# A change to a kernel

A Trainium2 kernel in raw Bass. Each change is traced through the code before it is run; then its result is given, and at the end why.

## The inputs

The reference program's inputs, by name, type and shape:

~~~text
x: float32 [2, 2048, 512]
ctx_1024: float32 [2, 128, 512]
mask_1xSxS2_ff0: float32 [1, 2048, 128]
L0_xattn_kernel_q: float32 [1, 1, 512, 512]
L0_xattn_kernel_k: float32 [1, 1, 512, 512]
L0_xattn_kernel_v: float32 [1, 1, 512, 512]
L0_xattn_bias_q: float32 [512]
L0_xattn_bias_k: float32 [512]
L0_xattn_bias_v: float32 [512]
L0_ffn_weight: float32 [512, 512]
L0_ffn_bias: float32 [512]
L1_xattn_W: float32 [512, 1024]
L1_xattn_b: float32 [512]
L1_ffn_Wg: float32 [512, 16]
L1_ffn_bg: float32 [16]
L1_ffn_w1: float32 [16, 512, 512]
L1_ffn_b1: float32 [16, 1]
L1_ffn_w2: float32 [16, 512, 512]
L1_ffn_b2: float32 [16, 1]
L1_ffn_w3: float32 [16, 512, 512]
L1_ffn_b3: float32 [16, 1]
~~~

## The kernel

This version passes the check below. Parts that the changes do not touch are left out, as marked.

~~~python
from collections import namedtuple
from contextlib import ExitStack
import numpy as np
import concourse.bass as bass
from concourse import mybir
F32 = mybir.dt.float32
F32R = mybir.dt.float32r
FP8 = mybir.dt.float8e4
U32 = mybir.dt.uint32
ALU = mybir.AluOpType
ACT = mybir.ActivationFunctionType
AX_X = mybir.AxisListType.X
P = 128
QBLK = 32
FP6_MAX = 7.5
FP6_TO_FP8 = 64.0
SCALE_FLOOR = 1e-30
LN_EPS = 1e-5
LOWEST = -3.0e38
def build(nc, io):
    B, S, D = io.x.shape
    KEYS = io.mask_t.shape[0]
    E = io.wg.shape[1]
    TOP = P
    C = D // P
    GRP = 4
    GT = GRP * P
    N = B * S // P
    G = N // GRP
    GB = G // B
    NB = D // QBLK
    SEG = G * E
    ROWS = B * E
    CB = B * KEYS
    assert D == 512 and KEYS == P and SEG == P and C == GRP and S % GT == 0
    ctx = ExitStack()
    sem_names = """
        c_ident c_misc c_ctx c_vbias c_late c_wq c_wk c_wv c_wf c_wc1 c_wc2
        a_set d_set g_set p_set d_chain g_chain
        p_av p_t1 p_t2 p_t3 p_t4 p_q p_f p_c p_s p_l
        d_x1 d_st1 d_st2 d_st3 d_st4 d_lo1 d_lo2 d_lo3 d_lo4 d_x2 d_x3 d_xs d_q8 d_amax d_s d_shi
        a_xn1 a_xc a_xn3 a_xn4 a_hi1 a_hi2 a_hi3 a_hi4 a_q a_s a_l
        g_r1 g_r2 g_r3 g_r4 g_x1b g_xd g_qlo g_x2b g_slo
        k_top k_cand k_exp k_tr k_out k_pos a_soft
        a_w d_w g_w p_tok a_thi d_tlo a_h d_hhi g_hlo p_h p_y d_y
    """.split()
    sm = namedtuple("Semaphores", sem_names)(*[ctx.enter_context(nc.semaphore(n)) for n in sem_names])
    XR = 10
    RAW = 3
    WR = 5
    sem_x = [ctx.enter_context(nc.semaphore(f"x_in{i}")) for i in range(XR)]
    sem_mask = [ctx.enter_context(nc.semaphore(f"mask_in{i}")) for i in range(2)]
    sem_seg = [ctx.enter_context(nc.semaphore(f"logits_out{i}")) for i in range(2)]
    sem_bn = [ctx.enter_context(nc.semaphore(f"sums{i}")) for i in range(4)]
    sem_x3 = [ctx.enter_context(nc.semaphore(f"x3_out{i}")) for i in range(2)]
    sem_xn4 = [ctx.enter_context(nc.semaphore(f"xn4_out{i}")) for i in range(2)]
    sem_raw = [ctx.enter_context(nc.semaphore(f"raw_in{i}")) for i in range(RAW)]
    sem_tok = [[ctx.enter_context(nc.semaphore(f"tok_in{i}{b}")) for b in range(B)] for i in range(2)]
    sem_add = [ctx.enter_context(nc.semaphore(f"added{b}")) for b in range(B)]
    top = [-(-nc.sbuf_base // 64) * 64]
    def place(name, shape, dt=F32, at=None):
        size = int(np.prod(shape[1:])) * mybir.dt.size(dt)
        off = top[0] if at is None else at
        if at is None:
            top[0] = off + -(-size // 32) * 32
        return nc.alloc_sbuf_tensor_at(name, shape, dt, offset=off)
    ident = place("ident", [P, P])
    segbase = place("segbase", [P, 1])
    bq = place("bq", [P, C])
    bk = place("bk", [P, C])
    bg = place("bg", [E, 1])
    eps_exp = place("minus_half", [P, 1])
    fbias = place("ffn_bias", [P, D])
    cbias = place("mix_bias", [P, B, D])
    at_seg = top[0]
    seg = place("seg_logits", [P, GT])
    b1 = place("b1", [P, E])
# ... lines 78 to 89 left out
    wg_h, wg_l = place("wg_h", [P, C, E], F32R), place("wg_l", [P, C, E], F32R)
    ids = place("ids", [P, ROWS], U32)
    vals = place("vals", [P, ROWS])
    phase_base = top[0]
    wq_h, wq_l = place("wq_h", [P, C, D], F32R), place("wq_l", [P, C, D], F32R)
# ... lines 95 to 119 left out
    xd_h, xd_l = place("xdT_h", [P, C, P], F32R), place("xdT_l", [P, C, P], F32R)
    at_cd = top[0]
    x2 = [place(f"x2_{i}", [P, D]) for i in range(2)]
    xn3 = place("xn3", [P, D])
    x3_h, x3_l = place("x3T_h", [P, C, P], F32R), place("x3T_l", [P, C, P], F32R)
    x3 = [place(f"x3_{i}", [P, D]) for i in range(2)]
    xn4 = [place(f"xn4_{i}", [P, D]) for i in range(2)]
    assert top[0] <= nc.sbuf_usable_end, (top[0], nc.sbuf_usable_end)
    KB = 1024
    stage = [place(f"stage{i}", [P, C, D], at=at)
             for i, at in enumerate((at_cd, at_cd + 8 * KB, at_wc, at_wc + 8 * KB))]
    vbias = place("v_bias", [P, D], at=at_cd + 16 * KB)
    ctx_raw = place("ctx_raw", [P, C, CB], at=at_ab)
    ctx_h = place("ctx_h", [P, C, CB], F32R, at=at_ab + 4 * KB)
    ctx_l = place("ctx_l", [P, C, CB], F32R, at=at_ab + 8 * KB)
    cm_h = place("ctx_mean_h", [P, C * B, P], F32R, at=at_ab + 4 * KB)
    cm_l = place("ctx_mean_l", [P, C * B, P], F32R, at=at_ab + 8 * KB)
    tw_h = place("setup_w_h", [P, C, D], F32R, at=at_x4)
    tw_l = place("setup_w_l", [P, C, D], F32R, at=at_x4 + 8 * KB)
    wv_h = place("wv_h", [P, C, D], F32R, at=at_wf)
    wv_l = place("wv_l", [P, C, D], F32R, at=at_wf + 8 * KB)
    wf8 = place("ffn_w_fp8", [P, C * D], FP8, at=at_lt)
    wstat = [place(f"ffn_w_stat{i}", [P, C * NB], at=at_seg + 256 * i) for i in range(3)]
    cmean = place("ctx_mean", [P, C * B], at=at_seg + KB)
    top[0] = phase_base
    left = [place(f"left{i}", [P, GT]) for i in range(3)]
    exps = place("exps", [P, GT])
    pos = place("pos", [P, TOP], U32)
    pack = place("pack", [P, 2 * TOP + 1])
    negm = place("negm", [P, 1])
    cand = place("cand", [ROWS, GB, 2 * TOP + 1])
    lv = [place(f"list_v{i}", [ROWS, 2 * TOP]) for i in range(2)]
    li = [place(f"list_i{i}", [ROWS, 2 * TOP]) for i in range(2)]
    ge = place("ge", [ROWS, TOP * 2])
    dif = place("dif", [ROWS, TOP * 2])
    top_v, top_i = place("top_v", [ROWS, TOP]), place("top_i", [ROWS, TOP])
    gmax = place("gmax", [ROWS, 4])
    eg = place("eg", [ROWS, GB])
    es = place("es", [ROWS, GB])
    w_raw = [place(f"w_raw{i}", [P, C, D]) for i in range(RAW)]
    w_h = [place(f"w_h{i}", [P, C, D], F32R) for i in range(WR)]
    w_l = [place(f"w_l{i}", [P, C, D], F32R) for i in range(WR)]
    tok = [place(f"tok{i}", [P, B, D]) for i in range(2)]
    tok_h, tok_l = place("tokT_h", [P, C, B * P], F32R), place("tokT_l", [P, C, B * P], F32R)
    h32 = [place(f"h32_{i}", [P, 2 * B * P]) for i in range(2)]
    h_h = [place(f"hT_h{i}", [P, C, B * P], F32R) for i in range(2)]
    h_l = [place(f"hT_l{i}", [P, C, B * P], F32R) for i in range(2)]
    y = [[place(f"y{i}{b}", [P, D]) for b in range(B)] for i in range(2)]
    assert top[0] <= nc.sbuf_usable_end, (top[0], nc.sbuf_usable_end)
    def banks(*names):
        return [ctx.enter_context(nc.psum_tensor(n, [P, GT], F32)) for n in names]
    ps = banks(*[f"bank{i}" for i in range(8)])
    ps_ta, ps_tb, ps_q, ps_av, ps_f, ps_c, ps_s = ps[0], ps[1], ps[2:4], ps[4], ps[5], ps[6], ps[7]
    ps_wf = (ps_ta, ps_av, ps_f, ps_c)
    ps_tok, ps_hid, ps_y = ps[0:2], ps[2:6], ps[6:8]
    def chunked(w):
        return w.rearrange("(c p) n -> p c n", p=P)
    def rows_on_all(v, n):
        return v.rearrange("(a n) -> a n", a=1).to_broadcast([P, n])
    def link(eng, ins, sem, chain):
        chain[0] += 1
        ins.then_inc(sem, 1)
        eng.wait_ge(sem, chain[0])
    def three_passes(pe, out, pairs):
        last = None
        n = 0
        for a_h, a_l, b_h, b_l in pairs:
            for a, b in ((a_h, b_h), (a_h, b_l), (a_l, b_h)):
                last = pe.matmul(out, a, b, start=(n == 0), stop=(n == 3 * len(pairs) - 1))
                n += 1
        return last
    def four_transposes(pe, bank, src):
        for c in range(C):
            last = pe.transpose(bank[:, c * P:(c + 1) * P], src[:, c * P:(c + 1) * P], ident[:, :])
        return last
    def blocks(t):
        return t.rearrange("p (n k) -> p n k", k=QBLK)
    def spread(s, n):
        return s.unsqueeze(2).to_broadcast([P, n, QBLK])
    def in4(bank):
        return bank[:, :].rearrange("p (c t) -> p c t", c=C)
    def batch(k):
        return k // (N // B)
    def cols(j):
        return slice((j % GRP) * P, (j % GRP + 1) * P)
    LAST = N + 3
    def valid(j):
        return 0 <= j < N
    def q_units(k):
        n = k + GRP + 1
        return (n // GRP, n % GRP, n) if 0 <= n < N else None
    def scores_of(k):
        g = (k + 1) // GRP
        return g if (k + 1) % GRP == 0 and 0 <= g < G else None
    def logits_of(k):
        g = (k - 6) // GRP
        return g if (k - 6) % GRP == 0 and 0 <= g < G else None
    def counts(order):
        at = {what: n + 1 for n, what in enumerate(order.split())}
        at["all"] = len(order.split())
        return at
    A = counts("wq ctx wk wv k k wc2 cm wf wf wf wf wc1")
    V = counts("wq ctx wk wg mean k k wf8 v v wf wf wf wf cm wc2 bias bias")
    T = counts("k k v v wf wf wf wf mix mix")
    GS = counts("half wv wf wc1")
# ... lines 225 to 228 left out
    when = {w: i for i, w in enumerate(order)}
    on_pool = [i < 4 or i % 3 == 2 for i in range(len(order))]
    lo_count = [sum(1 for n in range(i + 1) if on_pool[n] == on_pool[i]) for i in range(len(order))]
    AHEAD = 3
    def lo_done(eng, i):
        eng.wait_ge(sm.g_w if on_pool[i] else sm.d_w, lo_count[i])
    def phase1_over(eng):
        eng.wait_ge(sm.p_c, N)
        eng.wait_ge(sm.p_l, G)
        eng.wait_ge(sm.d_x3, N)
        eng.wait_ge(sm.a_l, G)
        for s in range(2):
            eng.wait_ge(sem_x3[s], 16 * (N // 2))
            eng.wait_ge(sem_xn4[s], 16 * (N // 2))
            eng.wait_ge(sem_seg[s], 16 * (G // 2))
    def setup_over(eng):
        eng.wait_ge(sm.a_set, A["all"])
        eng.wait_ge(sm.d_set, V["all"])
        eng.wait_ge(sm.p_set, T["all"])
    def w1_split(eng):
        eng.wait_ge(sm.g_set, GS["all"])
    def used(eng, i):
        e, layer = order[i]
        if layer == 2:
            eng.wait_ge(sm.p_y, B * (e + 1))
        else:
            eng.wait_ge(sm.p_h, 4 * e + 2 * layer + 2)
    block = ctx.enter_context(nc.Block())
    @block.sync
    def _(sp):
        def load_x(j):
            if j >= XR:
                sp.wait_ge(sm.d_x1, j - XR + 1)
            sp.dma_start(x_in[j % XR][:, :], x_tiles[j]).then_inc(sem_x[j % XR], 16)
        def load_mask(g):
            if g >= 2:
                sp.wait_ge(sm.d_s, g - 1)
            s = (g % GB) * GT
            sp.dma_start(mask[g % 2][:, :], io.mask_t[:, s:s + GT]).then_inc(sem_mask[g % 2], 16)
# ... lines 268 to 270 left out
        load_x(0)
        sp.dma_start(ident[:, :], io.ident).then_inc(sm.c_ident, 16)
        load_x(1)
        sp.dma_start(stage[0][:, :, :], chunked(io.wq)).then_inc(sm.c_wq, 16)
# ... lines 275 to 322 left out
        def load_raw(i):
            e, layer = order[i]
            if i >= RAW:
                sp.wait_ge(sm.a_w, i - RAW + 1)
                lo_done(sp, i - RAW)
            sp.dma_start(w_raw[i % RAW][:, :, :], chunked(io.w[layer][e])).then_inc(sem_raw[i % RAW], 16)
        phase1_over(sp)
        for i in range(RAW):
            load_raw(i)
        sp.wait_ge(sm.k_top, 1)
        sp.wait_ge(sm.a_soft, 1)
        sp.dma_start(cand[:, :, :], pack[:, :]).then_inc(sm.k_cand, 16)
        for i in range(RAW, len(order)):
            load_raw(i)
    @block.tensor
    def _(pe):
        def keep_warm(n, w, bank):
            for _ in range(n):
                pe.matmul(bank[:, :], w[:, 0, 0:P], w[:, 0, :], start=True, stop=True)
        def t1(j):
            pe.wait_ge(sm.a_xn1, j + 1)
            if j == 0:
                pe.wait_ge(sm.c_ident, 16)
            if j >= 10:
                pe.wait_ge(sm.d_lo2, j - 9)
            elif j >= 1:
                pe.wait_ge(sm.d_lo1, j)
            four_transposes(pe, ps_tb, xn1).then_inc(sm.p_t1, 1)
        def t4(j):
            pe.wait_ge(sm.a_xn4, j + 1)
            pe.wait_ge(sm.d_lo3, min(j + 2, N))
            if j >= 1:
                pe.wait_ge(sm.d_lo4, j)
            four_transposes(pe, ps_ta, xn4[j % 2]).then_inc(sm.p_t4, 1)
        def t2(j):
            pe.wait_ge(sm.g_xd, j + 1)
            pe.wait_ge(sm.d_lo1, min(j + 10, N))
            if j >= 1:
                pe.wait_ge(sm.d_lo2, j)
            four_transposes(pe, ps_tb, xd).then_inc(sm.p_t2, 1)
        def t3(j):
            pe.wait_ge(sm.a_xn3, j + 1)
            if j >= 2:
                pe.wait_ge(sm.d_lo4, j - 1)
            elif j >= 1:
                pe.wait_ge(sm.d_lo3, j)
            four_transposes(pe, ps_ta, xn3).then_inc(sm.p_t3, 1)
        def q_chunk(g, c, n):
            if n == 0:
                pe.wait_ge(sm.a_set, A["wq"])
                pe.wait_ge(sm.d_set, V["wq"])
            pe.wait_ge(sm.d_lo1, GRP * (g + 1))
            if n >= 2:
                pe.wait_ge(sm.a_q, n - 1)
            xh, xl = xT1[g % 2]
            e = slice(c * P, (c + 1) * P)
            three_passes(pe, ps_q[n % 2][:, :], [(wq_h[:, d, e], wq_l[:, d, e], xh[:, d, :], xl[:, d, :])
                                                 for d in range(C)]).then_inc(sm.p_q, 1)
        def scores(g):
            b = g // GB
            pe.wait_ge(sm.g_qlo, GRP * (g + 1))
            if g == 0:
                pe.wait_ge(sm.d_set, V["v"])
            pe.wait_ge(sm.a_s, g)
            pe.wait_ge(sm.a_l, max(0, g - 1))
            keys = slice(b * KEYS, (b + 1) * KEYS)
            three_passes(pe, ps_s[:, :], [(k_h[:, c, keys], k_l[:, c, keys], q_h[:, c, :], q_l[:, c, :])
                                          for c in range(C)]).then_inc(sm.p_s, 1)
        def attend(j):
            g, b = j // GRP, batch(j)
            pe.wait_ge(sm.g_slo, g + 1)
            pe.wait_ge(sm.d_x1, j)
            three_passes(pe, ps_av[:, :], [(s_h[:, cols(j)], s_l[:, cols(j)], v_h[:, b, :], v_l[:, b, :])])\
                .then_inc(sm.p_av, 1)
        def ffn(j):
            pe.wait_ge(sm.d_lo2, j + 1)
            pe.wait_ge(sm.d_x2, j)
            three_passes(pe, ps_f[:, :], [(xd_h[:, d, :], xd_l[:, d, :], wf_h[:, d, :], wf_l[:, d, :])
                                          for d in range(C)]).then_inc(sm.p_f, 1)
        def mix(j):
            pe.wait_ge(sm.d_lo3, j + 1)
            pe.wait_ge(sm.d_x3, j)
            three_passes(pe, ps_c[:, :], [(x3_h[:, d, :], x3_l[:, d, :], wc_h[:, d, :], wc_l[:, d, :])
                                          for d in range(C)]).then_inc(sm.p_c, 1)
        def logits(g):
            pe.wait_ge(sm.d_lo4, GRP * (g + 1))
            pe.wait_ge(sm.a_s, min(g + 2, G))
            pe.wait_ge(sm.a_l, g)
            three_passes(pe, ps_s[0:E, :], [(wg_h[:, d, :], wg_l[:, d, :], x4_h[:, d, :], x4_l[:, d, :])
                                            for d in range(C)]).then_inc(sm.p_l, 1)
        def keys():
            pe.wait_ge(sm.a_set, A["wk"])
            pe.wait_ge(sm.d_set, V["wk"])
            for c in range(C):
                e = slice(c * P, (c + 1) * P)
                out = (ps_av, ps_f)[c // 2][:, (c % 2) * CB:(c % 2 + 1) * CB]
                last = three_passes(pe, out, [(tw_h[:, d, e], tw_l[:, d, e], ctx_h[:, d, :], ctx_l[:, d, :])
                                              for d in range(C)])
                if c % 2:
                    last.then_inc(sm.p_set, 1)
        def values():
            pe.wait_ge(sm.a_set, A["wv"])
            pe.wait_ge(sm.g_set, GS["wv"])
            for b in range(B):
                keys = slice(b * KEYS, (b + 1) * KEYS)
                three_passes(pe, (ps_c, ps_s)[b][:, :],
                             [(ctx_h[:, d, keys], ctx_l[:, d, keys], wv_h[:, d, :], wv_l[:, d, :])
                              for d in range(C)]).then_inc(sm.p_set, 1)
        def ffn_weights():
            pe.wait_ge(sm.g_set, GS["wf"])
            pe.wait_ge(sm.d_set, V["v"])
            for kc in range(C):
                for oc in range(C):
                    last = pe.transpose(ps_wf[kc][:, oc * P:(oc + 1) * P],
                                        stage[3][:, oc, kc * P:(kc + 1) * P], ident[:, :])
                last.then_inc(sm.p_set, 1)
        def mean_mix():
            pe.wait_ge(sm.a_set, A["wc2"])
            pe.wait_ge(sm.d_set, V["wc2"])
            for b in range(B):
                three_passes(pe, (ps_av, ps_f)[b][:, :],
                             [(cm_h[:, d * B + b, :], cm_l[:, d * B + b, :], tw_h[:, d, :], tw_l[:, d, :])
                              for d in range(C)]).then_inc(sm.p_set, 1)
# ... lines 446 to 462 left out
        t1(8)
        mean_mix()
        setup_over(pe)
        attend(0)
        for k in range(LAST + 1):
            if k == 1:
                w1_split(pe)
            if valid(k - 2):
                t3(k - 2)
            if valid(k - 1):
                ffn(k - 1)
            if valid(k + 9):
                t1(k + 9)
            if scores_of(k) is not None:
                scores(scores_of(k))
            if q_units(k):
                q_chunk(*q_units(k))
            if valid(k - 3):
                if not q_units(k):
                    pe.wait_ge(sm.a_q, N)
                    keep_warm(8 if valid(k) else 12, wq_h, ps_q[0])
                t4(k - 3)
            if valid(k):
                t2(k)
            if valid(k + 1):
                attend(k + 1)
            if valid(k - 2):
                mix(k - 2)
            if logits_of(k) is not None:
                if not valid(k):
                    keep_warm(6, wq_h, ps_q[0])
                logits(logits_of(k))
        phase1_over(pe)
        pe.wait_ge(sm.k_out, 1)
        pe.transpose(ps[0][:, 0:ROWS], top_v[:, :], ident[0:ROWS, 0:ROWS]).then_inc(sm.k_tr, 1)
        pe.wait_ge(sm.k_out, 2)
        pe.transpose(ps[1][:, 0:ROWS], top_i[:, :], ident[0:ROWS, 0:ROWS]).then_inc(sm.k_tr, 1)
        def tokens(e):
            for b in range(B):
                pe.wait_ge(sem_tok[e % 2][b], 16 * (e // 2 + 1))
                if e == 0:
                    pe.wait_ge(sm.k_pos, 2)
                else:
                    pe.wait_ge(sm.d_tlo, B * (e - 1) + b + 1)
                four_transposes(pe, ps_tok[b], tok[e % 2][:, b, :]).then_inc(sm.p_tok, 1)
        def weights(i):
            pe.wait_ge(sm.a_w, i + 1)
            lo_done(pe, i)
            return w_h[i % WR], w_l[i % WR]
        def hidden(e, layer):
            i = when[(e, layer)]
            wh, wl = weights(i)
            if layer == 0:
                pe.wait_ge(sm.d_tlo, B * (e + 1))
                xh, xl = tok_h, tok_l
            else:
                pe.wait_ge(sm.g_hlo, 4 * e + 2)
                xh, xl = h_h[0], h_l[0]
            for pair in range(2):
                n = 4 * e + 2 * layer + pair
                if n >= 4:
                    pe.wait_ge(sm.a_h, n - 3)
                for o in range(2):
                    c = 2 * pair + o
                    f = slice(c * P, (c + 1) * P)
                    last = three_passes(pe, ps_hid[n % 4][:, o * B * P:(o + 1) * B * P],
                                        [(wh[:, d, f], wl[:, d, f], xh[:, d, :], xl[:, d, :]) for d in range(C)])
                last.then_inc(sm.p_h, 1)
        def outputs(e):
            i = when[(e, 2)]
            wh, wl = weights(i)
            pe.wait_ge(sm.g_hlo, 4 * e + 4)
            for b in range(B):
                n = B * e + b
                if e >= 1:
                    pe.wait_ge(sm.d_y, n - 1)
                t = slice(b * P, (b + 1) * P)
                three_passes(pe, ps_y[b][:, :], [(h_h[1][:, d, t], h_l[1][:, d, t], wh[:, d, :], wl[:, d, :])
                                                 for d in range(C)]).then_inc(sm.p_y, 1)
        wh, _ = weights(0)
        pe.wait_ge(sm.k_pos, 2)
        keep_warm(9, wh, ps_y[0])
        tokens(0)
# ... lines 546 to 559 left out
    def _(act):
        def norm(which, j, src, dst, sem, g_sem):
            act.wait_ge(g_sem, j + 1)
            r = rstd[which]
            n = j % slots[which]
            act.activation(dst[:, :], src[:, :], ACT.Identity, bias=r[:, n, 2:3], scale=r[:, n, 1:2])\
                .then_inc(sem, 1)
        def hi(sem, dst, src):
            act.activation(dst, src, ACT.Copy).then_inc(sem, 1)
        def setup(what):
# ... lines 570 to 578 left out
            if what == "k":
                act.wait_ge(sm.c_misc, CONSTS)
                kt = s32[:, :].rearrange("p (a t) -> p a t", a=2)
                for c in range(C):
                    act.wait_ge(sm.p_set, T["k"] - 1 + c // 2)
                    if c == 2:
                        act.wait_ge(sm.d_set, V["k"] - 1)
                    ins = act.activation(kt[:, c % 2, :], (ps_av, ps_f)[c // 2][:, (c % 2) * CB:(c % 2 + 1) * CB],
                                         ACT.Relu, bias=bk[:, c:c + 1])
                    if c % 2:
                        ins.then_inc(sm.a_set, 1)
            if what == "wv":
                act.wait_ge(sm.c_wv, 16)
# ... lines 592 to 608 left out
        def norm1(j):
            act.wait_ge(sm.p_t1, j)
            norm(0, j, x_in[j % XR], xn1, sm.a_xn1, sm.g_r1)
        def hi1(j):
            act.wait_ge(sm.p_t1, j + 1)
            act.wait_ge(sm.p_q, max(0, GRP * (j // GRP - 1)))
            hi(sm.a_hi1, xT1[j // GRP % 2][0][:, :, cols(j)], in4(ps_tb))
        def q_relu(g, c, n):
            if n == 0:
                act.wait_ge(sm.c_misc, CONSTS)
            act.wait_ge(sm.p_q, n + 1)
            if n >= 2:
                act.wait_ge(sm.g_qlo, n - 1)
            act.activation(q32[n % 2][:, :], ps_q[n % 2][:, :], ACT.Relu, bias=bq[:, c:c + 1])
            act.wait_ge(sm.p_s, g)
            act.activation(q_h[:, c, :], ps_q[n % 2][:, :], ACT.Relu, bias=bq[:, c:c + 1]).then_inc(sm.a_q, 1)
        def s_relu(g):
            act.wait_ge(sm.p_s, g + 1)
            act.wait_ge(sm.g_slo, g)
            if g == 0:
                act.wait_ge(sm.d_set, V["v"])
            act.activation(s32[:, :], ps_s[:, :], ACT.Relu, scale=float(D) ** -0.5).then_inc(sm.a_s, 1)
# ... lines 631 to 665 left out
        for k in range(LAST + 1):
# ... lines 667 to 674 left out
            if valid(j):
                act.wait_ge(sm.d_st2, j + 1)
                act.wait_ge(sm.d_q8, j)
                act.activation(xc[:, :], x1[j % 2][:, :], ACT.Identity, bias=mv[1][:, j % 4, 0:1], scale=-1.0)\
                    .then_inc(sm.a_xc, 1)
            g = logits_of(k - 1)
            if g is not None:
                act.wait_ge(sm.p_l, g + 1)
                if g == 0:
                    act.wait_ge(sm.c_late, LATE)
                if g >= 1:
                    act.wait_ge(sem_seg[(g - 1) % 2], 16 * ((g - 1) // 2 + 1))
                act.activation(lt[:, :], ps_s[0:E, :], ACT.Identity, bias=bg[:, 0:1]).then_inc(sm.a_l, 1)
            j = k + 9
            if valid(j):
# ... lines 690 to 696 left out
            g = scores_of(k)
            if g is not None:
                s_relu(g)
            if q_units(k):
                q_relu(*q_units(k))
            j = k - 3
            if valid(j):
                act.wait_ge(sm.p_t4, j + 1)
                act.wait_ge(sm.p_l, j // GRP)
                hi(sm.a_hi4, x4_h[:, :, cols(j)], in4(ps_ta))
            j = k
            if valid(j):
                act.wait_ge(sm.p_t2, j + 1)
                act.wait_ge(sm.p_f, j)
                hi(sm.a_hi2, xd_h[:, :, :], in4(ps_tb))
            j = k - 1
            if valid(j):
                act.wait_ge(sm.p_t3, j)
                norm(2, j, x2[j % 2], xn3, sm.a_xn3, sm.g_r3)
            j = k + 10
            if valid(j):
                norm1(j)
        phase1_over(act)
        def split_hi(i):
            act.wait_ge(sem_raw[i % RAW], 16 * (i // RAW + 1))
            if i >= WR:
                used(act, i - WR)
            hi(sm.a_w, w_h[i % WR][:, :, :], w_raw[i % RAW][:, :, :])
        act.wait_ge(sm.k_exp, 1)
        act.activation(exps[:, :], seg[:, :], ACT.Exp, bias=negm[:, 0:1], accum_out=pack[:, 2 * TOP:2 * TOP + 1])\
            .then_inc(sm.a_soft, 1)
        for i in range(AHEAD):
            split_hi(i)
        act.wait_ge(sm.k_exp, 2)
        act.activation(eg[:, :], cand[:, :, 0], ACT.Exp, bias=gmax[:, 1:2]).then_inc(sm.a_soft, 1)
        act.wait_ge(sm.k_exp, 3)
        act.activation(ge[:, 0:TOP], top_v[:, :], ACT.Exp, bias=gmax[:, 1:2]).then_inc(sm.a_soft, 1)
        def token_hi(e):
            for b in range(B):
                act.wait_ge(sm.p_tok, B * e + b + 1)
                act.wait_ge(sm.p_h, max(0, 4 * (e - 1) + 2))
                hi(sm.a_thi, tok_h[:, :, b * P:(b + 1) * P], in4(ps_tok[b]))
        def relu(e, layer, pair):
            n = 4 * e + 2 * layer + pair
            act.wait_ge(sm.p_h, n + 1)
            if n >= 2:
                act.wait_ge(sm.g_hlo, n - 1)
            act.activation(h32[n % 2][:, :], ps_hid[n % 4][:, :], ACT.Relu, bias=(b1, b2)[layer][:, e:e + 1])\
                .then_inc(sm.a_h, 1)
        token_hi(0)
        nxt = AHEAD
        for e in range(E):
            if nxt < len(order):
                split_hi(nxt)
                nxt += 1
            relu(e, 0, 0)
            relu(e, 0, 1)
            if e + 1 < E:
                token_hi(e + 1)
            for _ in range(2):
                if nxt < len(order) and e > 0:
                    split_hi(nxt)
                    nxt += 1
            relu(e, 1, 0)
            relu(e, 1, 1)
        assert nxt == len(order)
    @block.vector
    def _(dve):
        chain = [0]
        def then(ins):
            link(dve, ins, sm.d_chain, chain)
        bn_count = [0] * 4
        def sums(which, j, src):
            dve.bn_stats(bn6[which][:, j % 2, :], src[:, :]).then_inc(sem_bn[which], 1)
            bn_count[which] += 1
        def mean_var(which, j, sem):
            dve.wait_ge(sem_bn[which], bn_count[which])
            dve.bn_aggr(mv[which][:, j % slots[which], :], bn6[which][:, j % 2, :]).then_inc(sem, 1)
        def stats(which, j, src, sem):
            sums(which, j, src)
            mean_var(which, j, sem)
        def lo(sem, dst, src, hi_part):
            dve.tensor_tensor(dst, src, hi_part, ALU.subtract).then_inc(sem, 1)
        def quantise_scales(am, r75, sc, rec):
            then(dve.tensor_scalar(sc, am, r75, SCALE_FLOOR, ALU.mult, ALU.max))
            then(dve.reciprocal(rec, sc))
        def setup(what):
            if what == "wg":
                dve.wait_ge(sm.c_misc, CONSTS)
                then(dve.tensor_copy(wg_h[:, :, :], wg_raw[:, :, :]))
                lo(sm.d_set, wg_l[:, :, :], wg_raw[:, :, :], wg_h[:, :, :])
            if what == "wq":
# ... lines 789 to 796 left out
            if what == "k":
                kt = s32[:, :].rearrange("p (a t) -> p a t", a=2)
                for h in range(2):
                    dve.wait_ge(sm.a_set, A["k"] - 1 + h)
                    then(dve.tensor_copy(k_h[:, 2 * h:2 * h + 2, :], kt))
                    lo(sm.d_set, k_l[:, 2 * h:2 * h + 2, :], kt, k_h[:, 2 * h:2 * h + 2, :])
            if what == "v":
                dve.wait_ge(sm.c_vbias, 16)
                for b in range(B):
                    dve.wait_ge(sm.p_set, T["v"] - 1 + b)
                    dve.wait_ge(sm.d_set, V["v"] - B + b)
                    then(dve.tensor_tensor(s32[:, :], (ps_c, ps_s)[b][:, :], vbias[:, :], ALU.add))
                    then(dve.tensor_scalar(s32[:, :], s32[:, :], 0.0, None, ALU.max))
                    then(dve.tensor_copy(v_h[:, b, :], s32[:, :]))
                    lo(sm.d_set, v_l[:, b, :], s32[:, :], v_h[:, b, :])
            if what == "wf8":
                dve.wait_ge(sm.c_wf, 16)
                w = stage[3][:, :, :].rearrange("p c (n k) -> p (c n) k", k=QBLK)
                am, sc, rec = (t[:, :] for t in wstat)
                then(dve.tensor_reduce(am, w, AX_X, ALU.max, apply_absolute_value=True))
                quantise_scales(am, 1.0 / FP6_MAX, sc, rec)
                then(dve.tensor_scalar(rec, rec, 1.0 / FP6_TO_FP8, None, ALU.mult))
                then(dve.tensor_scalar(sc, sc, FP6_TO_FP8, None, ALU.mult))
                dve.tensor_tensor(wf8[:, :].rearrange("p (n k) -> p n k", k=QBLK), w, spread(rec, C * NB),
                                  ALU.mult, saturate=False)\
                    .then_inc(sm.d_set, 1)
            if what == "wf":
# ... lines 824 to 826 left out
            if what == "mean":
                then(dve.tensor_reduce(cmean[:, :], ctx_raw[:, :, :].rearrange("p c (b t) -> p (c b) t", b=B),
                                       AX_X, ALU.add))
                dve.tensor_scalar(cmean[:, :], cmean[:, :], 1.0 / KEYS, None, ALU.mult).then_inc(sm.d_set, 1)
            if what == "cm":
                dve.wait_ge(sm.a_set, A["cm"])
                lo(sm.d_set, cm_l[:, :, :], cmean[:, :].unsqueeze(2).to_broadcast([P, C * B, P]), cm_h[:, :, :])
            if what == "wc2":
                dve.wait_ge(sm.a_set, A["wc2"])
                lo(sm.d_set, tw_l[:, :, :], stage[1][:, :, :], tw_h[:, :, :])
            if what == "bias":
                dve.wait_ge(sm.c_late, LATE)
                for b in range(B):
                    dve.wait_ge(sm.p_set, T["mix"] - 1 + b)
                    dve.tensor_tensor(cbias[:, b, :], (ps_av, ps_f)[b][:, :], cbias[:, b, :], ALU.add)\
                        .then_inc(sm.d_set, 1)
        def stats1(j):
            dve.wait_ge(sem_x[j % XR], 16 * (j // XR + 1))
            stats(0, j, x_in[j % XR], sm.d_st1)
        def lo1(j):
            i = j // GRP % 2
            dve.wait_ge(sm.a_hi1, j + 1)
            lo(sm.d_lo1, xT1[i][1][:, :, cols(j)], in4(ps_tb), xT1[i][0][:, :, cols(j)])
        def s_mask(g):
            dve.wait_ge(sm.a_s, g + 1)
            dve.wait_ge(sem_mask[g % 2], 16 * (g // 2 + 1))
            dve.tensor_tensor(s32[:, :], s32[:, :], mask[g % 2][:, :], ALU.add).then_inc(sm.d_s, 1)
            dve.wait_ge(sm.d_s, g + 1)
            dve.wait_ge(sm.p_av, GRP * g)
            dve.tensor_copy(s_h[:, :], s32[:, :]).then_inc(sm.d_shi, 1)
# ... lines 857 to 886 left out
        stats1(9)
        setup("bias")
        setup_over(dve)
        for k in range(LAST + 1):
# ... lines 891 to 893 left out
            if valid(j):
                dve.wait_ge(sm.p_av, j + 1)
                dve.wait_ge(sem_x[j % XR], 16 * (j // XR + 1))
                dve.scalar_tensor_tensor(x1[j % 2][:, :], ps_av[:, :], 0.0, x_in[j % XR][:, :], ALU.max, ALU.add)\
                    .then_inc(sm.d_x1, 1)
            j = k - 3
            if valid(j):
                dve.wait_ge(sm.p_c, j + 1)
                dve.wait_ge(sm.g_x2b, j + 1)
                if j >= 2:
                    dve.wait_ge(sem_x3[j % 2], 16 * (j // 2))
                    dve.wait_ge(sm.a_xn4, j - 1)
                dve.tensor_tensor(x3[j % 2][:, :], ps_c[:, :], x2[j % 2][:, :], ALU.add).then_inc(sm.d_x3, 1)
            if valid(k):
                dve.wait_ge(sm.d_x1, k + 1)
# ... lines 909 to 913 left out
            if valid(k):
                dve.wait_ge(sm.a_xc, k + 1)
                dve.tensor_reduce(amax[:, :], blocks(xc[:, :]), AX_X, ALU.max, apply_absolute_value=True)\
                    .then_inc(sm.d_amax, 1)
            if valid(j):
                mean_var(3, j, sm.d_st4)
            if valid(k):
# ... lines 921 to 923 left out
                if k >= 1:
                    dve.wait_ge(sm.g_xd, k)
                dve.tensor_scalar(xs[:, :], amax[:, :], r[:, 2:3], SCALE_FLOOR, ALU.mult, ALU.max)\
                    .then_inc(sm.d_xs, 1)
                dve.wait_ge(sm.d_xs, k + 1)
                then(dve.reciprocal(xrec[:, :], xs[:, :]))
                then(dve.tensor_scalar(xrq[:, :], xrec[:, :], r[:, 1:2], -1.0 / FP6_TO_FP8, ALU.mult, ALU.mult))
                dve.tensor_tensor(blocks(q8[:, :]), blocks(xc[:, :]), spread(xrq[:, :], NB), ALU.mult, saturate=False)\
                    .then_inc(sm.d_q8, 1)
            j = k - 2
# ... lines 934 to 940 left out
            if valid(j):
                dve.wait_ge(sm.p_f, j + 1)
                dve.wait_ge(sm.g_x1b, j + 1)
                dve.tensor_tensor(x2[j % 2][:, :], ps_f[:, :], x1[j % 2][:, :], ALU.add).then_inc(sm.d_x2, 1)
                dve.wait_ge(sm.d_x2, j + 1)
                stats(2, j, x2[j % 2], sm.d_st3)
            g = scores_of(k)
            if g is not None:
                s_mask(g)
            j = k + 10
            if valid(j):
                dve.wait_ge(sem_x[j % XR], 16 * (j // XR + 1))
                sums(0, j, x_in[j % XR])
            if valid(k - 3):
                j = k - 3
                dve.wait_ge(sm.a_hi4, j + 1)
                lo(sm.d_lo4, x4_l[:, :, cols(j)], in4(ps_ta), x4_h[:, :, cols(j)])
            j = k + 10
            if valid(j):
                mean_var(0, j, sm.d_st1)
            if valid(k):
                dve.wait_ge(sm.a_hi2, k + 1)
                lo(sm.d_lo2, xd_l[:, :, :], in4(ps_tb), xd_h[:, :, :])
        phase1_over(dve)
        last = seg
        for r in range(TOP // 8):
            now = seg if r == 0 else left[r % 3]
            eight = pack[:, 8 * r:8 * r + 8]
            chain[0] += 1
            dve.max(eight, now[:, :]).then_inc(sm.d_chain, 1)
            if r >= 1:
                dve.max_index(pos[:, 8 * r - 8:8 * r], pack[:, 8 * r - 8:8 * r], last[:, :])
            dve.wait_ge(sm.d_chain, chain[0])
            if r == 0:
                dve.tensor_scalar(negm[:, :], pack[:, 0:1], -1.0, None, ALU.mult).then_inc(sm.k_exp, 1)
            if r + 1 < TOP // 8:
                then(dve.match_replace(left[(r + 1) % 3][:, :], eight, now[:, :], LOWEST))
            else:
                then(dve.max_index(pos[:, 8 * r:8 * r + 8], eight, now[:, :]))
            last = now
        dve.tensor_scalar(pack[:, TOP:2 * TOP], pos[:, :], segbase[:, 0:1], None, ALU.add).then_inc(sm.k_top, 1)
        dve.wait_ge(sm.k_cand, 16)
        then(dve.tensor_reduce(gmax[:, 0:1], cand[:, :, 0], AX_X, ALU.max))
        dve.tensor_scalar(gmax[:, 1:2], gmax[:, 0:1], -1.0, None, ALU.mult).then_inc(sm.k_exp, 1)
        def exchange(va, vb, ia, ib, hv, hi_i, lv_=None, lo_i=None, shape=None):
            m, d = shape(ge), shape(dif)
            dve.tensor_tensor(m, va, vb, ALU.is_ge)
            dve.tensor_tensor(hv, va, vb, ALU.max)
            if lv_ is not None:
                dve.tensor_tensor(lv_, va, vb, ALU.min)
            then(dve.tensor_tensor(d, ia, ib, ALU.subtract))
            then(dve.tensor_tensor(d, m, d, ALU.mult))
            if lo_i is not None:
                dve.tensor_tensor(lo_i, ia, d, ALU.subtract)
            return dve.tensor_tensor(hi_i, ib, d, ALU.add)
        two = lambda t: t[:, 0:2 * TOP].rearrange("p (a t) -> p a t", a=2)
        cv, ci = cand[:, :, 0:TOP], cand[:, :, TOP:2 * TOP]
        then(exchange(cv[:, 0::2, :], cv[:, 1::2, ::-1], ci[:, 0::2, :], ci[:, 1::2, ::-1],
                      two(lv[0]), two(li[0]), shape=two))
        now = 0
        s = TOP // 2
        while s:
            half = lambda t, h: t[:, :].rearrange("p (n h s) -> p n h s", h=2, s=s)[:, :, h, :]
            part = lambda t: t[:, 0:TOP].rearrange("p (n s) -> p n s", s=s)
            a, b = lv[now], li[now]
            c, d = lv[1 - now], li[1 - now]
            then(exchange(half(a, 0), half(a, 1), half(b, 0), half(b, 1),
                          half(c, 0), half(d, 0), half(c, 1), half(d, 1), shape=part))
            now = 1 - now
            s //= 2
        one = lambda t: t[:, 0:TOP]
        a, b = lv[now], li[now]
        exchange(a[:, 0:TOP], a[:, 2 * TOP - 1:TOP - 1:-1], b[:, 0:TOP], b[:, 2 * TOP - 1:TOP - 1:-1],
                 top_v[:, :], top_i[:, :], shape=one).then_inc(sm.k_exp, 1)
        dve.wait_ge(sm.k_exp, 3)
        dve.wait_ge(sm.a_soft, 2)
        then(dve.tensor_tensor(es[:, :], eg[:, :], cand[:, :, 2 * TOP], ALU.mult))
        then(dve.tensor_reduce(gmax[:, 2:3], es[:, :], AX_X, ALU.add))
        then(dve.reciprocal(gmax[:, 3:4], gmax[:, 2:3]))
        dve.wait_ge(sm.a_soft, 3)
        dve.tensor_scalar(top_v[:, :], ge[:, 0:TOP], gmax[:, 3:4], None, ALU.mult).then_inc(sm.k_out, 1)
        dve.wait_ge(sm.k_out, 1)
        dve.tensor_copy(gmax[:, 2:3], gmax[:, 3:4]).then_inc(sm.k_out, 1)
        dve.wait_ge(sm.k_tr, 2)
        dve.tensor_copy(ids[:, :], ps[1][:, 0:ROWS]).then_inc(sm.k_pos, 1)
        dve.tensor_copy(vals[:, :], ps[0][:, 0:ROWS]).then_inc(sm.k_pos, 1)
        dve.wait_ge(sm.k_pos, 2)
        def split_lo(i):
            if on_pool[i]:
                return
            dve.wait_ge(sm.a_w, i + 1)
            lo(sm.d_w, w_l[i % WR][:, :, :], w_raw[i % RAW][:, :, :], w_h[i % WR][:, :, :])
        def token_lo(e):
            for b in range(B):
                t = slice(b * P, (b + 1) * P)
                dve.wait_ge(sm.a_thi, B * e + b + 1)
                lo(sm.d_tlo, tok_l[:, :, t], in4(ps_tok[b]), tok_h[:, :, t])
        def hidden_hi(e, layer, pair):
            n = 4 * e + 2 * layer + pair
            dve.wait_ge(sm.a_h, n + 1)
            if layer == 0:
                dve.wait_ge(sm.p_h, 4 * e)
            else:
                dve.wait_ge(sm.p_y, B * e)
            src = h32[n % 2][:, :].rearrange("p (a t) -> p a t", a=2)
            dve.tensor_copy(h_h[layer][:, 2 * pair:2 * pair + 2, :], src).then_inc(sm.d_hhi, 1)
        def weighted(e, b):
            dve.wait_ge(sm.p_y, B * e + b + 1)
            if e >= 2:
                dve.wait_ge(sem_add[b], 16 * (e - 1))
            dve.tensor_scalar(y[e % 2][b][:, :], ps_y[b][:, :], b3[:, e:e + 1], vals[:, b * E + e:b * E + e + 1],
                              ALU.add, ALU.mult).then_inc(sm.d_y, 1)
        token_lo(0)
        nxt = AHEAD
        for i in range(nxt):
            split_lo(i)
        for e in range(E):
            if nxt < len(order):
                split_lo(nxt)
                nxt += 1
# ... lines 1061 to 1064 left out
            for n in range(2):
                if nxt < len(order) and e > 0:
                    split_lo(nxt)
                    nxt += 1
# ... lines 1069 to 1075 left out
    def _(pool):
        chain = [0]
        def then(ins):
            link(pool, ins, sm.g_chain, chain)
        def rstd_of(which, j, d_sem, sem):
            r, m = rstd[which][:, j % slots[which], :], mv[which][:, j % slots[which], :]
            pool.wait_ge(d_sem, j + 1)
            then(pool.tensor_scalar(r[:, 0:1], m[:, 1:2], LN_EPS, None, ALU.add))
            then(pool.tensor_tensor(r[:, 1:2], r[:, 0:1], eps_exp[:, :], ALU.pow))
            if which == 1:
                pool.tensor_scalar(r[:, 2:3], r[:, 1:2], 1.0 / FP6_MAX, None, ALU.mult).then_inc(sem, 1)
            else:
                pool.tensor_scalar(r[:, 2:3], m[:, 0:1], r[:, 1:2], -1.0, ALU.mult, ALU.mult).then_inc(sem, 1)
        def lo(sem, dst, src, hi_part):
            pool.tensor_tensor(dst, src, hi_part, ALU.subtract).then_inc(sem, 1)
        then(pool.memset(eps_exp[:, :], -0.5))
        pool.tensor_scalar(rstd[0][:, 0, 3:4], eps_exp[:, :], 1.0, None, ALU.mult).then_inc(sm.g_set, 1)
        def q_lo(g, c, n):
            pool.wait_ge(sm.a_q, n + 1)
            lo(sm.g_qlo, q_l[:, c, :], q32[n % 2][:, :], q_h[:, c, :])
        def s_lo(g):
            pool.wait_ge(sm.d_shi, g + 1)
            lo(sm.g_slo, s_l[:, :], s32[:, :], s_h[:, :])
        def rstd1(j):
            rstd_of(0, j, sm.d_st1, sm.g_r1)
# ... lines 1101 to 1115 left out
        pool.tensor_tensor(w, wf8[:, :].rearrange("p (n k) -> p n k", k=QBLK), spread(wstat[1][:, :], C * NB),
                           ALU.mult).then_inc(sm.g_set, 1)
        q_lo(*q_units(-2))
        rstd1(8)
# ... lines 1120 to 1126 left out
        for k in range(LAST + 1):
            if valid(k - 2):
                j = k - 2
                pool.wait_ge(sm.a_xn3, j + 1)
                pool.tensor_tensor(x2[j % 2][:, :], x2[j % 2][:, :], cbias[:, batch(j), :], ALU.add)\
                    .then_inc(sm.g_x2b, 1)
            if valid(k):
# ... lines 1134 to 1136 left out
            if valid(k):
                pool.wait_ge(sm.d_xs, k + 1)
                then(pool.tensor_scalar(xs64[:, :], xs[:, :], FP6_TO_FP8, None, ALU.mult))
                pool.wait_ge(sm.d_q8, k + 1)
                pool.wait_ge(sm.p_t2, k)
                pool.tensor_tensor(blocks(xd[:, :]), blocks(q8[:, :]), spread(xs64[:, :], NB), ALU.mult)\
                    .then_inc(sm.g_xd, 1)
            if valid(k):
                pool.wait_ge(sm.a_xc, k + 1)
                pool.tensor_tensor(x1[k % 2][:, :], x1[k % 2][:, :], fbias[:, :], ALU.add).then_inc(sm.g_x1b, 1)
            if valid(k - 1):
                rstd_of(2, k - 1, sm.d_st3, sm.g_r3)
            g = scores_of(k)
            if g is not None:
                s_lo(g)
            if q_units(k):
# ... lines 1153 to 1156 left out
        def split_lo(i):
            if on_pool[i]:
                pool.wait_ge(sm.a_w, i + 1)
                lo(sm.g_w, w_l[i % WR][:, :, :], w_raw[i % RAW][:, :, :], w_h[i % WR][:, :, :])
        def gather(e):
            if e >= 2:
                pool.wait_ge(sm.p_tok, B * (e - 1))
            for b in range(B):
                r = b * E + e
                pool.indirect_dma_start(
                    out=tok[e % 2][:, b, :], out_offset=None, in_=io.xn4,
                    in_offset=bass.IndirectOffsetOnAxis(ap=ids[:, r:r + 1], axis=0),
                ).then_inc(sem_tok[e % 2][b], 16)
        def hidden_lo(e, layer, pair):
            n = 4 * e + 2 * layer + pair
            pool.wait_ge(sm.d_hhi, n + 1)
            src = h32[n % 2][:, :].rearrange("p (a t) -> p a t", a=2)
            part = slice(2 * pair, 2 * pair + 2)
            lo(sm.g_hlo, h_l[layer][:, part, :], src, h_h[layer][:, part, :])
        def add(e):
            for b in range(B):
                r = b * E + e
                pool.wait_ge(sm.d_y, B * e + b + 1)
                if e >= 1:
                    pool.wait_ge(sem_add[b], 16 * e)
                pool.indirect_dma_start(
                    out=out_rows, out_offset=bass.IndirectOffsetOnAxis(ap=ids[:, r:r + 1], axis=0),
                    in_=y[e % 2][b][:, :], in_offset=None, compute_op=ALU.add,
                ).then_inc(sem_add[b], 16)
        out_rows = io.out.rearrange("b s d -> (b s) d")
        for i in range(AHEAD):
            split_lo(i)
        pool.wait_ge(sm.k_pos, 1)
        gather(0)
        gather(1)
# ... lines 1192 to 1212 left out
INPUTS = [
# ... lines 1214 to 1235 left out
CONSTS = 16 * 3
LATE = 16 * 8
def kernel(**inputs):
# ... lines 1239 to 1248 left out
    for name, a in arrays.items():
        io[name] = nc.dram_tensor(name, a.shape, mybir.dt.from_np(a.dtype), kind="ExternalInput").ap()
    shape = arrays["x"].shape
    io["w"] = [io["w1"], io["w2"], io["w3"]]
    io["out"] = nc.dram_tensor("out", shape, F32, kind="ExternalOutput").ap()
    io["xn4"] = nc.dram_tensor("xn4", (shape[0] * shape[1], shape[2]), F32, kind="Internal").ap()
# ... lines 1255 to 1258 left out
~~~

## The check

Each version is built for the chip and then run in the instruction-level simulator with its race detector on. The run must end, and the outputs must be finite and agree with the reference within bounds. A version can fail by a data race, a semaphore race, a deadlock, NaN or inf, wrong values, a read of memory that it has not written, or a refusal by the build. The simulator fills memory that was never written with NaN and refuses most reads of bytes that still belong to an earlier tile. The race detector takes semaphore waits and drains, with what follows from them, as order. Queue order serves between TensorE's matmuls and transposes, except in the row-tile case below; on another engine it does not order a compute instruction's write after an earlier compute instruction's read, whatever the distance. It also counts as data races, when nothing orders them, two engines on one PSUM bank and 32-partition quadrant, reads included; two matmuls from different row tiles of one tiling mode into one bank and quadrant; and two Pool instructions in which different Q7 cores both read or both write the same 16 partitions, the cores being counted from each operand's start partition. A wait on an engine's compute instruction covers its earlier compute instructions. Most reads of SBUF or PSUM bytes last written under another tensor's name are refused, padding included.

## Change 1, to the kernel above

~~~diff
--- before.py
+++ after.py
@@ -41,7 +41,7 @@
         d_x1 d_st1 d_st2 d_st3 d_st4 d_lo1 d_lo2 d_lo3 d_lo4 d_x2 d_x3 d_xs d_q8 d_amax d_s d_shi
         a_xn1 a_xc a_xn3 a_xn4 a_hi1 a_hi2 a_hi3 a_hi4 a_q a_s a_l
         g_r1 g_r2 g_r3 g_r4 g_x1b g_xd g_qlo g_x2b g_slo
-        k_top k_cand k_exp k_tr k_out k_pos a_soft
+        k_top k_cand k_sum k_exp k_tr k_out k_pos a_soft
         a_w d_w g_w p_tok a_thi d_tlo a_h d_hhi g_hlo p_h p_y d_y
     """.split()
     sm = namedtuple("Semaphores", sem_names)(*[ctx.enter_context(nc.semaphore(n)) for n in sem_names])
@@ -150,7 +150,7 @@
     cand = place("cand", [ROWS, GB, 2 * TOP + 1])
     lv = [place(f"list_v{i}", [ROWS, 2 * TOP]) for i in range(2)]
     li = [place(f"list_i{i}", [ROWS, 2 * TOP]) for i in range(2)]
-    ge = place("ge", [ROWS, TOP * 2])
+    ge = [place(f"ge{i}", [ROWS, TOP * 2]) for i in range(2)]
     dif = place("dif", [ROWS, TOP * 2])
     top_v, top_i = place("top_v", [ROWS, TOP]), place("top_i", [ROWS, TOP])
     gmax = place("gmax", [ROWS, 4])
@@ -493,10 +493,10 @@
                     keep_warm(6, wq_h, ps_q[0])
                 logits(logits_of(k))
         phase1_over(pe)
+        pe.wait_ge(sm.k_sum, 1)
+        pe.transpose(ps[1][:, 0:ROWS], top_i[:, :], ident[0:ROWS, 0:ROWS]).then_inc(sm.k_tr, 1)
         pe.wait_ge(sm.k_out, 1)
         pe.transpose(ps[0][:, 0:ROWS], top_v[:, :], ident[0:ROWS, 0:ROWS]).then_inc(sm.k_tr, 1)
-        pe.wait_ge(sm.k_out, 2)
-        pe.transpose(ps[1][:, 0:ROWS], top_i[:, :], ident[0:ROWS, 0:ROWS]).then_inc(sm.k_tr, 1)
         def tokens(e):
             for b in range(B):
                 pe.wait_ge(sem_tok[e % 2][b], 16 * (e // 2 + 1))
@@ -730,7 +730,7 @@
         act.wait_ge(sm.k_exp, 2)
         act.activation(eg[:, :], cand[:, :, 0], ACT.Exp, bias=gmax[:, 1:2]).then_inc(sm.a_soft, 1)
         act.wait_ge(sm.k_exp, 3)
-        act.activation(ge[:, 0:TOP], top_v[:, :], ACT.Exp, bias=gmax[:, 1:2]).then_inc(sm.a_soft, 1)
+        act.activation(ge[1][:, 0:TOP], top_v[:, :], ACT.Exp, bias=gmax[:, 1:2]).then_inc(sm.a_soft, 1)
         def token_hi(e):
             for b in range(B):
                 act.wait_ge(sm.p_tok, B * e + b + 1)
@@ -982,47 +982,71 @@
         dve.wait_ge(sm.k_cand, 16)
         then(dve.tensor_reduce(gmax[:, 0:1], cand[:, :, 0], AX_X, ALU.max))
         dve.tensor_scalar(gmax[:, 1:2], gmax[:, 0:1], -1.0, None, ALU.mult).then_inc(sm.k_exp, 1)
-        def exchange(va, vb, ia, ib, hv, hi_i, lv_=None, lo_i=None, shape=None):
-            m, d = shape(ge), shape(dif)
-            dve.tensor_tensor(m, va, vb, ALU.is_ge)
-            dve.tensor_tensor(hv, va, vb, ALU.max)
-            if lv_ is not None:
-                dve.tensor_tensor(lv_, va, vb, ALU.min)
-            then(dve.tensor_tensor(d, ia, ib, ALU.subtract))
-            then(dve.tensor_tensor(d, m, d, ALU.mult))
-            if lo_i is not None:
-                dve.tensor_tensor(lo_i, ia, d, ALU.subtract)
-            return dve.tensor_tensor(hi_i, ib, d, ALU.add)
+        def put(ins):
+            chain[0] += 1
+            ins.then_inc(sm.d_chain, 1)
+            return chain[0]
+        def need(n):
+            dve.wait_ge(sm.d_chain, n)
+        Stage = namedtuple("Stage", "va vb ia ib high_v high_i low_v low_i shape")
         two = lambda t: t[:, 0:2 * TOP].rearrange("p (a t) -> p a t", a=2)
+        one = lambda t: t[:, 0:TOP]
         cv, ci = cand[:, :, 0:TOP], cand[:, :, TOP:2 * TOP]
-        then(exchange(cv[:, 0::2, :], cv[:, 1::2, ::-1], ci[:, 0::2, :], ci[:, 1::2, ::-1],
-                      two(lv[0]), two(li[0]), shape=two))
+        stages = [Stage(cv[:, 0::2, :], cv[:, 1::2, ::-1], ci[:, 0::2, :], ci[:, 1::2, ::-1],
+                        two(lv[0]), two(li[0]), None, None, two)]
         now = 0
-        s = TOP // 2
-        while s:
-            half = lambda t, h: t[:, :].rearrange("p (n h s) -> p n h s", h=2, s=s)[:, :, h, :]
-            part = lambda t: t[:, 0:TOP].rearrange("p (n s) -> p n s", s=s)
-            a, b = lv[now], li[now]
-            c, d = lv[1 - now], li[1 - now]
-            then(exchange(half(a, 0), half(a, 1), half(b, 0), half(b, 1),
-                          half(c, 0), half(d, 0), half(c, 1), half(d, 1), shape=part))
+        reach = TOP // 2
+        while reach:
+            def half(t, h, s=reach):
+                return t[:, :].rearrange("p (n h s) -> p n h s", h=2, s=s)[:, :, h, :]
+            def part(t, s=reach):
+                return t[:, 0:TOP].rearrange("p (n s) -> p n s", s=s)
+            a, b, c, d = lv[now], li[now], lv[1 - now], li[1 - now]
+            stages.append(Stage(half(a, 0), half(a, 1), half(b, 0), half(b, 1),
+                                half(c, 0), half(d, 0), half(c, 1), half(d, 1), part))
             now = 1 - now
-            s //= 2
-        one = lambda t: t[:, 0:TOP]
+            reach //= 2
         a, b = lv[now], li[now]
-        exchange(a[:, 0:TOP], a[:, 2 * TOP - 1:TOP - 1:-1], b[:, 0:TOP], b[:, 2 * TOP - 1:TOP - 1:-1],
-                 top_v[:, :], top_i[:, :], shape=one).then_inc(sm.k_exp, 1)
-        dve.wait_ge(sm.k_exp, 3)
+        stages.append(Stage(a[:, 0:TOP], a[:, 2 * TOP - 1:TOP - 1:-1], b[:, 0:TOP], b[:, 2 * TOP - 1:TOP - 1:-1],
+                            top_v[:, :], top_i[:, :], None, None, one))
+        values_done = ids_done = chain[0]
+        for i in range(len(stages) + 1):
+            v = stages[i] if i < len(stages) else None
+            w = stages[i - 1] if i >= 1 else None
+            if v:
+                need(values_done)
+                is_a = v.shape(ge[i % 2])
+                values_done = put(dve.tensor_tensor(is_a, v.va, v.vb, ALU.is_ge))
+            if w:
+                need(ids_done)
+                was_a, step = w.shape(ge[(i - 1) % 2]), w.shape(dif)
+                minus = put(dve.tensor_tensor(step, w.ia, w.ib, ALU.subtract))
+            if v:
+                values_done = put(dve.tensor_tensor(v.high_v, v.va, v.vb, ALU.max))
+            if w:
+                need(minus)
+                times = put(dve.tensor_tensor(step, was_a, step, ALU.mult))
+            if v and v.low_v is not None:
+                values_done = put(dve.tensor_tensor(v.low_v, v.va, v.vb, ALU.min))
+            if w:
+                need(times)
+                if w.low_i is not None:
+                    put(dve.tensor_tensor(w.low_i, w.ia, step, ALU.subtract))
+                ids_done = put(dve.tensor_tensor(w.high_i, w.ib, step, ALU.add))
+            if i == len(stages) - 1:
+                need(values_done)
+                dve.tensor_copy(gmax[:, 2:3], gmax[:, 1:2]).then_inc(sm.k_exp, 1)
+        need(ids_done)
         dve.wait_ge(sm.a_soft, 2)
-        then(dve.tensor_tensor(es[:, :], eg[:, :], cand[:, :, 2 * TOP], ALU.mult))
+        dve.tensor_tensor(es[:, :], eg[:, :], cand[:, :, 2 * TOP], ALU.mult).then_inc(sm.k_sum, 1)
+        dve.wait_ge(sm.k_sum, 1)
         then(dve.tensor_reduce(gmax[:, 2:3], es[:, :], AX_X, ALU.add))
         then(dve.reciprocal(gmax[:, 3:4], gmax[:, 2:3]))
+        dve.wait_ge(sm.k_tr, 1)
+        dve.tensor_copy(ids[:, :], ps[1][:, 0:ROWS]).then_inc(sm.k_pos, 1)
         dve.wait_ge(sm.a_soft, 3)
-        dve.tensor_scalar(top_v[:, :], ge[:, 0:TOP], gmax[:, 3:4], None, ALU.mult).then_inc(sm.k_out, 1)
-        dve.wait_ge(sm.k_out, 1)
-        dve.tensor_copy(gmax[:, 2:3], gmax[:, 3:4]).then_inc(sm.k_out, 1)
+        dve.tensor_scalar(top_v[:, :], ge[1][:, 0:TOP], gmax[:, 3:4], None, ALU.mult).then_inc(sm.k_out, 1)
         dve.wait_ge(sm.k_tr, 2)
-        dve.tensor_copy(ids[:, :], ps[1][:, 0:ROWS]).then_inc(sm.k_pos, 1)
         dve.tensor_copy(vals[:, :], ps[0][:, 0:ROWS]).then_inc(sm.k_pos, 1)
         dve.wait_ge(sm.k_pos, 2)
         def split_lo(i):
~~~

### Trace

1. The diff, hunk by hunk.
 - Semaphore list: adds `k_sum`.
 - Placement: `ge` becomes two [ROWS, 256] F32 buffers, `ge0` and `ge1`, so later phase-2 tensors shift.
 - PE: `top_i` is transposed into `ps[1]` first, on `k_sum` 1. `top_v` follows into `ps[0]` on `k_out` 1. The `k_out` 2 wait goes.
 - ACT: the third Exp writes `ge[1][:, 0:TOP]`.
 - DVE: `exchange` is replaced by a list of stages. The value work of stage i is interleaved with the index work of stage i-1, on `d_chain` counts. `k_exp` 3 now comes from a `gmax` copy, `k_sum` from the `es` product. `ids` is copied before the `top_v` scaling.

2. Semaphores and space. About 115 semaphores are printed, against the 256 on the core, of which some are reserved. The extra buffer costs 256*4 = 1024 bytes per partition. The printed phase-2 tensors come to roughly 170 KiB with the weights at 104 KiB; the base includes left-out lines, so the total cannot be formed, and growth is small.

3. Does the 1 KiB shift expose phase-1 bytes? Tensors after `ge1` lie over different phase-1 tensors. DVE, ACT, PE and SP each call `phase1_over` before phase-2 work. It waits for the last `p_c`, `p_l`, `d_x3`, `a_l` and all output DMAs. Later `keep_warm` reads of `wq_h` precede the last `logits`, so `p_l` G covers them. Pool's transition is left out, but its printed gather waits on `k_pos`, downstream of DVE's `phase1_over`. Each phase-2 tensor is still written under its own name before being read.

4. Shapes. `two` on `cv[:, 0::2, :]` means GB = 4, so G = 8, E = 16, ROWS = 32. Stage 0 merges 4 lists into 2. `reach` runs 64, 32, 16, 8, 4, 2, 1, seven stages, plus the last: 9 stages, indices 0 to 8, with i running 0 to 9. At `reach` 64, `half` is [32, 2, 64] and `part` of 128 columns is [32, 2, 64]. At `reach` 1 both are [32, 128, 1]. The defaults `s=reach` bind at definition, so deferred calls of `v.shape` keep their own reach. Would a late binding have spoiled them? Not with these defaults. The `Stage` field order is high_v, high_i, low_v, low_i, and the middle constructor passes `half(c, 0), half(d, 0), half(c, 1), half(d, 1)`, which matches.

5. First trips. Let the count after the `gmax` reduce be K.
 - i=0: need K; is_ge writes `ge[0]` (K+1); max writes `lv[0]` (K+2). `values_done` = K+2.
 - i=1: need K+2; is_ge reads `lv[0]`, writes `ge[1]` (K+3). need K; `minus` writes `dif` from `cand` (K+4). max writes `lv[1]` (K+5). need K+4; `times` reads `ge[0]` (K+6). min writes `lv[1]` (K+7). need K+6; high_i writes `li[0]` (K+8).
 - i=2: need K+7; is_ge writes `ge[0]`, whose reader K+6 has been waited for. need K+8; `minus` rewrites `dif`, whose reader K+8 is done, and reads `li[0]`. max writes `lv[0]`, whose readers K+3, K+5, K+7 are covered.
 All increments of `d_chain` come from DVE, as `link` and `put` share one `chain`, so a count names one instruction.

6. Does the mask survive until it is used? At i, `was_a` is `ge[(i-1) % 2]`, written at i-1, while stage i writes the other buffer. At i=1 the read is `ge[0]`; is_ge first rewrites it at i=2, after `need(times)`. RAW on the mask is covered by the wait on `minus`, issued later on the same engine.

7. A middle trip, i=5. Stage 5 reads `lv[0]` and writes `lv[1]`; stage 4 indices read `li[1]` and write `li[0]`. The former readers of `li[0]`, in stage 3's index work at i=4, precede `ids_done`. low_i and high_i write disjoint halves and both read `dif`, unmodified until `need(ids_done)` at i=6. The in-place `times` has identical input and output access patterns.

8. The end. At i=8 stage 8 has `ge[0]`, and `low_v` None, so `values_done` names the max into `top_v`. Stage 7's `times` reads `ge[1]` and `need(times)` follows. Then `need(values_done)` and the `gmax` copy raise `k_exp` to 3. Could ACT overwrite a mask still needed? ACT writes `ge[1]`; at i=9 `was_a` is `ge[8 % 2]` = `ge[0]`. The parity fits nine stages, and the last reader of `ge[1]` completed before `k_exp` 3. ACT reads `top_v`, complete by then.

9. `gmax`. The copy reads column 1, which ACT also only reads, and writes column 2. Column 1's writer, the earlier `k_exp` 2 instruction, is covered by later `d_chain` waits. The reduce into column 2 comes after `need(ids_done)`, on an instruction issued after the copy, and after the `k_sum` wait, so write after write is ordered. Reciprocal is chained, so column 3 is complete for the scaling.

10. `top_i` to PE. The i=9 high_i writes `top_i`; `need(ids_done)` precedes the `es` product that raises `k_sum`. PE's wait on 1 therefore covers `top_i`. `es` itself is awaited by `k_sum` before the reduce. `eg` has `a_soft` 2.

11. PSUM. PE writes `ps[1]`, raises `k_tr` to 1, and DVE copies `ids` after that wait. PE's next write is to `ps[0]`, another bank; the Trainium skill's PSUM page makes collisions a matter of bank and quadrant, so the two do not collide. `tokens(0)` later writes both banks after `k_pos` 2, and `vals`' completion covers the earlier `ids` copy. `k_tr` rises only from PE, in order.

12. `top_v` overwritten: DVE waits `a_soft` 3, so ACT's read of `top_v` and its write of `ge[1]` are complete. PE reads `top_v` only after `k_out` 1. The removed `gmax` copy supported only `k_out` 2, whose printed waiter is removed with it.

13. The earlier gather. Pool waits `k_pos` 1, now met once `ids` lands but before `vals`. It reads only `ids` and DRAM `xn4`, whose writes `phase1_over` covered. `weighted` reads `vals` after the DVE wait on `k_pos` 2.

14. Cycle? DVE waits `k_tr` 1, PE needs `k_sum` 1, already raised. DVE waits `a_soft` 3, ACT needs `k_exp` 3, raised at i=8. PE's second transpose needs `k_out` 1, then DVE waits `k_tr` 2. Every wait points backwards. ACT's `split_hi(0..2)` before its second Exp needs only raw loads already queued.

15. Weighing. No step left a fault open. Operands remain F32 SBUF on DVE starting at partition 0, and PSUM reads are single-input. The riskiest new access is ACT's write to `ge[1]` while stage 8's indices are pending; `need(times)` at i=8 and the use of `ge[0]` at i=9 close it. The forecast is a pass.

Verdict before the run: it passes the check (chance of passing: 92 in 100).

### Result

The version passed the check.

## Why change 1 passed

A near version failed with a data race:

~~~text
RaceCondition: Single-core race (core 0)
READ(eg_173) without proper synchronization with prior op WRITE(eg_173) which is Activation instruction #356, but this READ is only synchronized with Activation instructions through #352.
Prior Instruction I-6847 : ACT Activation wait:S[k_exp]>=2 out=[dt.float32@eg_173_set:[[4, 32], [1, 4]]] in=[dt.float32@cand_162_set:[[1028, 32], [257, 4]], dt.float32@gmax_172_set+1:[[4, 32], [1, 1]], 1, 0] func=ActivationFunctionType.Exp  update:S[a_soft]++1
[cut]
~~~

From that version to this one:

~~~diff
--- before.py
+++ after.py
@@ -1038,4 +1038,5 @@
                 dve.tensor_copy(gmax[:, 2:3], gmax[:, 1:2]).then_inc(sm.k_exp, 1)
         need(ids_done)
+        dve.wait_ge(sm.a_soft, 2)
         dve.tensor_tensor(es[:, :], eg[:, :], cand[:, :, 2 * TOP], ALU.mult).then_inc(sm.k_sum, 1)
         dve.wait_ge(sm.k_sum, 1)
~~~

The riskiest read is `eg` in `dve.tensor_tensor(es[:, :], eg[:, :], cand[:, :, 2 * TOP], ALU.mult)`. ScalarE writes `eg` in the Exp that waits `k_exp` 2 and then raises `a_soft`; the printed `dve.wait_ge(sm.a_soft, 2)` orders that write before the product. The near version lacks exactly this line. Its message names the pair: the read of `eg_173` and ACT's Exp with `wait:S[k_exp]>=2`, while DVE is synchronized with Activation only through #352, before #356. `need(ids_done)` cannot help, since `d_chain` is raised by DVE alone, and the later `dve.wait_ge(sm.a_soft, 3)` comes after the read. The rule, that another engine's write needs a semaphore wait before the read, is in the message and in the Trainium skill's overview of independent engines.

The rest of the rewrite holds by counts. With nine stages, ACT's third Exp writes `ge[1]`; the last DVE read of a mask in that buffer is stage 7's `times`, which `need(times)` covers before the `gmax` copy raises `k_exp` to 3. Stage 8's mask sits in `ge[0]`. `top_i` is complete at `need(ids_done)`, before `k_sum` releases PE's transpose into `ps[1]`, and `k_tr` 1 precedes the `ids` copy.

On a chip. No chip run of this version is shown, and a pass in the simulator leaves that open.

The trace in hindsight. The forecast was right. Steps 8, 10 and 11 decide it; step 10 names the line the near version lacks, though in one short clause ("`eg` has `a_soft` 2"), while step 15 ranks the `ge[1]` write as riskiest.
Step 4's counts are right: `reach` 64, 32, 16, 8, 4, 2, 1 is seven, and 1 + 7 + 1 gives the 9 it states. Step 15's "Operands remain F32 SBUF on DVE" is too broad, since the moved copy writes `ids`, which is U32; this does not affect the verdict.
Steps 2, 3 and 13 lean on left-out placements and Pool lines; the pass settles that space suffices and, for the simulator only, that the shifted buffers and earlier gather are ordered there.

To carry over. When a software-pipelined rewrite replaces chained steps on one engine, check that each operand written by another engine is still ordered before its first read, by a wait on that engine's semaphore or by what follows from other waits; waits on the reader's own chain do not cover it.
